# A change to a kernel

A Trainium2 kernel in Tile. Each change is traced through the code before it is run; then its result is given, and at the end why.

## The inputs

From the reference program:

~~~python
kernel_name = 'mk_conv_seq_d4_conv_nhwc256_015a15'
~~~

The reference program's inputs, by name, type and shape:

~~~text
x: float32 [4, 64, 256, 256]
L0_conv_z: float32 [1, 256, 33]
L0_conv_Xw1: float32 [33, 64]
L0_conv_Xb1: float32 [64]
L0_conv_Xw2: float32 [64, 64]
L0_conv_Xb2: float32 [64]
L0_conv_Xw3: float32 [64, 64]
L0_conv_Xb3: float32 [64]
L0_conv_Xwo: float32 [64, 64]
L0_conv_Xfreq: float32 [1, 64]
L0_conv_Yw1: float32 [33, 64]
L0_conv_Yb1: float32 [64]
L0_conv_Yw2: float32 [64, 64]
L0_conv_Yb2: float32 [64]
L0_conv_Yw3: float32 [64, 64]
L0_conv_Yb3: float32 [64]
L0_conv_Ywo: float32 [64, 64]
L0_conv_Yfreq: float32 [1, 64]
L0_conv_bias: float32 [64]
L1_conv_z: float32 [1, 256, 33]
L1_conv_Xw1: float32 [33, 64]
L1_conv_Xb1: float32 [64]
L1_conv_Xw2: float32 [64, 64]
L1_conv_Xb2: float32 [64]
L1_conv_Xw3: float32 [64, 64]
L1_conv_Xb3: float32 [64]
L1_conv_Xwo: float32 [64, 64]
L1_conv_Xfreq: float32 [1, 64]
L1_conv_Yw1: float32 [33, 64]
L1_conv_Yb1: float32 [64]
L1_conv_Yw2: float32 [64, 64]
L1_conv_Yb2: float32 [64]
L1_conv_Yw3: float32 [64, 64]
L1_conv_Yb3: float32 [64]
L1_conv_Ywo: float32 [64, 64]
L1_conv_Yfreq: float32 [1, 64]
L1_conv_bias: float32 [64]
L2_conv_v: float32 [2, 1, 1, 256, 256]
L2_conv_conv_w: float32 [2, 64, 64]
L2_conv_tau: float32 [2, 1, 1, 256, 256]
L3_conv_z: float32 [1, 256, 33]
L3_conv_Xw1: float32 [33, 64]
L3_conv_Xb1: float32 [64]
L3_conv_Xw2: float32 [64, 64]
L3_conv_Xb2: float32 [64]
L3_conv_Xw3: float32 [64, 64]
L3_conv_Xb3: float32 [64]
L3_conv_Xwo: float32 [64, 64]
L3_conv_Xfreq: float32 [1, 64]
L3_conv_Yw1: float32 [33, 64]
L3_conv_Yb1: float32 [64]
L3_conv_Yw2: float32 [64, 64]
L3_conv_Yb2: float32 [64]
L3_conv_Yw3: float32 [64, 64]
L3_conv_Yb3: float32 [64]
L3_conv_Ywo: float32 [64, 64]
L3_conv_Yfreq: float32 [1, 64]
L3_conv_bias: float32 [64]
~~~

## The kernel

This version passes the check below.

~~~python
import math
import numpy as np
import concourse.bass as bass
import concourse.tile as tile
from concourse import mybir
from concourse._compat import with_exitstack
F32 = mybir.dt.float32
F32R = mybir.dt.float32r
AF = mybir.ActivationFunctionType
ALU = mybir.AluOpType
PSUM = bass.MemoryType.PSUM
DRAM = bass.MemoryType.DRAM
B, C, S, EMB, ORD = 4, 64, 256, 33, 64
P = 128
ROW = S + P
GT = 8
BUFS = {"res": 1, "y": 3, "co": 2}
INV_2PI = float(np.float32(1.0 / (2.0 * math.pi)))
MAGIC = float(1.5 * 2.0**23)
C1 = 6.28125
C2 = 2028.0 / 2.0**20
C3 = float(np.float32(2.0 * math.pi - C1 - C2))
PI_IN = float(np.nextafter(np.float32(math.pi), np.float32(0)))
def ap(t, offset, dims):
    return bass.AP(tensor=t.tensor, offset=t.offset + offset, ap=dims)
@with_exitstack
def conv_seq_kernel(ctx, tc, x, fz, fw, bias, decay, haar, haar_row, factors, vt, taut, wmix, out):
    nc = tc.nc
    const = ctx.enter_context(tc.tile_pool(name="const", bufs=1))
    dram = ctx.enter_context(tc.tile_pool(name="dram", bufs=1, space=DRAM))
    hbt = const.tile([P, P], F32, name="hbt")
    hb = const.tile([P, P], F32R, name="hb")
    hbr = const.tile([P, P], F32R, name="hbr")
    hrow = const.tile([P, 2, P], F32, name="hrow")
    nc.sync.dma_start(hbt, haar[0])
    nc.sync.dma_start(hrow, haar_row)
    hsinv, ident = hrow[:, 0, :], hrow[:, 1, :]
    wb = const.tile([P, 2, P], F32, name="wb")
    nc.vector.memset(wb, 0.0)
    for r in range(2):
        nc.sync.dma_start(wb[r * C : (r + 1) * C, r, :], wmix)
    bsb = const.tile([P, 3, C], F32, name="bsb")
    nc.sync.dma_start(bsb, ap(bias, 0, [[0, P], [C, 3], [1, C]]))
    scales = dram.tile([S // 4 // GT, P, 2, GT, 16], F32, name="scales")
    pads = [dram.tile([C, 2, ROW], F32, name=f"pad{layer}") for layer in range(3)]
    with tc.tile_pool(name="filt", bufs=2) as fp, tc.tile_pool(name="fps", bufs=4, space=PSUM) as fps:
        signs = fp.tile([P, P], F32, name="signs", bufs=1)
        nc.sync.dma_start(signs, haar[1])
        nc.scalar.copy(hb, signs)
        nc.scalar.copy(hbr, hbt)
        vts = fp.tile([P, 2, S // 4, 16], F32, name="vts", bufs=1)
        nc.scalar.dma_start(vts[:, 0], vt)
        nc.scalar.dma_start(vts[:, 1], taut)
        fac = fp.tile([P, 2, S // 4, 16], F32, name="fac", bufs=1)
        nc.scalar.dma_start(fac, factors)
        dsb = fp.tile([C, S], F32, name="dsb", bufs=1)
        nc.sync.dma_start(dsb, decay)
        zs, ws = [], []
        for layer in range(3):
            z = fp.tile([EMB, S + 2 * ORD], F32, name=f"z{layer}", tag="z", bufs=3)
            nc.sync.dma_start(z, fz[layer])
            w = fp.tile([ORD, 2, 3 * ORD + 4], F32, name=f"w{layer}", tag="w", bufs=3)
            nc.sync.dma_start(w, fw[layer])
            zs.append(z)
            ws.append(w)
        cur = {}
        both = [(layer, axis) for layer in range(3) for axis in range(2)]
        for step in range(3):
            for layer, axis in both:
                z, w = zs[layer], ws[layer]
                ps = fps.tile([ORD, S], F32, name=f"fp{step}_{layer}_{axis}", tag="fps")
                if step == 0:
                    nc.tensor.matmul(ps, z[:, S + axis * ORD : S + (axis + 1) * ORD], z[:, :S], start=True, stop=True)
                else:
                    nc.tensor.matmul(
                        ps, w[:, axis, (step - 1) * ORD : step * ORD], cur[layer, axis], start=True, stop=True
                    )
                par = 3 * ORD
                u = fp.tile([ORD, S], F32, name=f"u{step}_{layer}_{axis}", tag="u", bufs=3)
                nc.vector.tensor_scalar(
                    u, ps, w[:, axis, par + step : par + step + 1], w[:, axis, par + 3 : par + 4], ALU.add, ALU.mult
                )
                k = fp.tile([ORD, S], F32, name=f"k{step}_{layer}_{axis}", tag="k", bufs=3)
                nc.vector.tensor_scalar(k, u, INV_2PI, MAGIC, ALU.mult, ALU.add)
                nc.vector.tensor_scalar(k, k, -MAGIC, None, ALU.add)
                for c in (C1, C2, C3):
                    nc.vector.scalar_tensor_tensor(u, k, -c, u, ALU.mult, ALU.add)
                nc.vector.tensor_scalar(u, u, PI_IN, -PI_IN, ALU.min, ALU.max)
                h = fp.tile([ORD, S], F32, name=f"h{step}_{layer}_{axis}", tag="h", bufs=12)
                nc.scalar.activation(h, u, AF.Sin)
                cur[layer, axis] = h
        for layer, axis in both:
            w = ws[layer]
            ps = fps.tile([C, S], F32, name=f"fo_{layer}_{axis}", tag="fps")
            nc.tensor.matmul(ps, w[:, axis, 2 * ORD : 3 * ORD], cur[layer, axis], start=True, stop=True)
            f = fp.tile([C, ROW], F32, name=f"f_{layer}_{axis}", tag="f")
            nc.vector.memset(f[:, S:], 0.0)
            nc.vector.scalar_tensor_tensor(
                f[:, :S], ps, 1.0 / (2 * S) if axis == 0 else 1.0, dsb, ALU.mult, ALU.mult
            )
            nc.sync.dma_start(pads[layer][:, axis, :], f)
        for i in range(2):
            nc.vector.tensor_mul(vts[:, i], vts[:, i], fac[:, i])
            nc.sync.dma_start(
                scales[:, :, i].rearrange("n p g j -> p n (g j)"), vts[:, i].rearrange("p (n g) j -> p n (g j)", g=GT)
            )
    zpool = ctx.enter_context(tc.tile_pool(name="zpool", bufs=1))
    tp = ctx.enter_context(tc.tile_pool(name="toep", bufs=5))
    io = ctx.enter_context(tc.tile_pool(name="io", bufs=2))
    mx = ctx.enter_context(tc.tile_pool(name="mx", bufs=2))
    psm = ctx.enter_context(tc.tile_pool(name="psm", bufs=4, space=PSUM))
    psx = ctx.enter_context(tc.tile_pool(name="psx", bufs=2, space=PSUM))
    z = zpool.tile([P, 2, S, C], F32, name="z")
    sd = zpool.tile([P, 8, 2, 2, P], F32, name="sd")
    keep = [dram.tile([C, P, 2, 2, P], F32, name=f"keep{b}") for b in range(B)]
    coef = [dram.tile([2, C, P, S], F32, name=f"coef{b}") for b in range(B)]
    late = dram.tile([B, C, P, 2, S], F32, name="late")
    def toeplitz(layer, c, name):
        t = tp.tile([P, 2, S], F32, name=name, tag="toep")
        nc.sync.dma_start(t, ap(pads[layer], c * 2 * ROW, [[1, P], [ROW, 2], [1, S]]))
        return t
    def bank(name):
        return psm.tile([P, 2, S], F32, name=name, tag="mm")
    def contract(ps, src, t):
        for m in range(2):
            nc.tensor.matmul(ps[:, m, :], src[:, 0, m * P : (m + 1) * P], t[:, ::-1], start=True, stop=False)
            nc.tensor.matmul(ps[:, m, P:], src[:, 1, m * P : (m + 1) * P], t[:, : P - 1 : -1], start=False, stop=True)
    def first(b, st, key, layer, new):
        def run(c):
            s = st[c]
            ps = bank(f"p{new}_{b}_{c}")
            contract(ps, s[key], s[layer][:, 0, :])
            a = io.tile([P, 2, S], F32, name=f"{new}_{b}_{c}", tag="mid")
            nc.scalar.copy(a, ps)
            s[new] = a
        return run
    def second(b, st, key, layer, res, new, tag, ahead=None):
        def run(c):
            s = st[c]
            if ahead is not None:
                s[ahead] = toeplitz(ahead, c, f"t{ahead}_{b}_{c}")
            ps = bank(f"p{new}_{b}_{c}")
            contract(ps, s[key], s[layer][:, 1, :])
            y = io.tile([P, 2, S], F32, name=f"{new}_{b}_{c}", tag=tag, bufs=BUFS[tag])
            nc.vector.scalar_tensor_tensor(y, s[res], bsb[:, layer, c : c + 1], ps, ALU.mult, ALU.add)
            s[new] = y
        return run
    def butterfly(b):
        d = mx.tile([P, 2, C], F32, name=f"bfly_{b}", tag="mag")
        nc.vector.tensor_sub(d, z[:, :, 0, :], z[:, :, 1, :])
        nc.vector.tensor_add(z[:, :, 0, :], z[:, :, 0, :], z[:, :, 1, :])
        nc.vector.tensor_copy(z[:, :, 1, :], d)
    events = []
    def at(tick, place, run, unit):
        events.append((tick, place, len(events), run, unit))
    def stream(stages, ticks):
        for unit, tick in enumerate(ticks):
            for s, stage in enumerate(stages):
                if stage is not None:
                    at(tick + s, -s, stage, unit)
    def convolutions(b, ticks, in_parts=False):
        st = {}
        def load(c):
            xt = io.tile([P, 2, S], F32, name=f"x_{b}_{c}", tag="in", bufs=4)
            nc.sync.dma_start(xt, x[b, c].rearrange("(k p) w -> p k w", p=P))
            st[c] = {"x": xt, 0: toeplitz(0, c, f"t0_{b}_{c}")}
        last_second = second(b, st, "a1", 1, "y0", "y1", "res")
        def pairs(c):
            last_second(c)
            v = st.pop(c)["y1"].rearrange("p k (w e) -> p k w e", e=2)
            t = sd[:, c % 8]
            nc.vector.tensor_add(t[:, :, 0, :], v[:, :, :, 0], v[:, :, :, 1])
            nc.vector.tensor_sub(t[:, :, 1, :], v[:, :, :, 0], v[:, :, :, 1])
            nc.scalar.dma_start(keep[b][c], t)
        def levels(steps):
            def run(n):
                t = sd[:, n % 2 * 4 : n % 2 * 4 + 4]
                for step in steps:
                    v = t[:, :, :, 0, :].rearrange("p c k (w e) -> p (c k) w e", e=2 * step)
                    even, odd = v[:, :, :, 0], v[:, :, :, step]
                    nc.vector.tensor_sub(odd, even, odd)
                    nc.vector.scalar_tensor_tensor(even, even, 2.0, odd, ALU.mult, ALU.subtract)
            return run
        parts = {}
        def split(c):
            w = parts[c] = mx.tile([P, 2, 2, S], F32R, name=f"sp_{b}_{c}", tag="f4")
            t = sd[:, c % 8].rearrange("p k e w -> p k (e w)")
            nc.scalar.copy(w[:, 0], t)
            nc.vector.tensor_tensor(w[:, 1], t, w[:, 0].bitcast(F32), ALU.subtract)
        def down(c):
            ps = bank(f"pz_{b}_{c}")
            flat = "p k w -> p (k w)"
            if in_parts:
                for i in range(2):
                    nc.tensor.matmul(
                        ps.rearrange(flat), hbr, parts[c][:, i].rearrange(flat), start=(i == 0), stop=(i == 1)
                    )
            else:
                nc.tensor.matmul(
                    ps.rearrange(flat), hbt, sd[:, c % 8].rearrange("p k e w -> p (k e w)"), start=True, stop=True
                )
            t = io.tile([P, 2, S], F32, name=f"co_{b}_{c}", tag="co", bufs=BUFS["co"])
            nc.scalar.copy(t, ps)
            nc.sync.dma_start(coef[b][:, c].rearrange("k p w -> p k w"), t)
        stream(
            [load, first(b, st, "x", 0, "a0"), second(b, st, "a0", 0, "x", "y0", "y", ahead=1), first(b, st, "y0", 1, "a1"), pairs],
            ticks,
        )
        for n in range(C // 4):
            end = ticks[4 * n + 3] + 4
            for s, steps in enumerate([(1,), (2, 4), (8, 16, 32, 64)]):
                at(end + 1 + s, 1, levels(steps), n)
            for j in range(4):
                if in_parts:
                    at(end + 3 + j, 2, split, 4 * n + j)
                at(end + 4 + j, 2, down, 4 * n + j)
        return ticks[-1] + 11
    def mixing(b, start, n_act):
        st = {}
        def load(g):
            f = mx.tile([P, 2, S], F32, name=f"f_{b}_{g}", tag="f", bufs=3)
            nc.sync.dma_start(f, coef[b].rearrange("k c p w -> (k c) p w")[:, 2 * g : 2 * g + 2])
            st[g] = {"f": f}
            if g % GT == 0:
                t = mx.tile([P, 2, GT, 16], F32, name=f"vt_{b}_{g}", tag="vt")
                nc.sync.dma_start(t, scales[g // GT])
                st["vt", g // GT] = t
        def scale(g, i):
            return st["vt", g // GT][:, i, g % GT, :]
        def over(g, i, n):
            return scale(g, i)[:, :n].unsqueeze(2).to_broadcast([P, n, C])
        def mix(g):
            f = st[g]["f"]
            ps = psx.tile([P, 2, 2, S], F32, name=f"px_{b}_{g}", tag="mix")
            for q in range(2):
                for h in range(2):
                    nc.tensor.matmul(
                        ps[:, h, q, :],
                        f[:, q, h * P : (h + 1) * P],
                        wb.rearrange("p r n -> p (r n)"),
                        start=True,
                        stop=True,
                    )
            if g == 0:
                one, two = ps[:, :, 0, :P], ps[:, :, 0, P:]
                d = mx.tile([P, 2, P], F32, name=f"d_{b}", tag="mag")
                nc.vector.tensor_copy(d, two)
                nc.vector.tensor_sub(two, one, d)
                nc.vector.tensor_add(one, one, d)
            f4 = mx.tile([P, 16, C], F32, name=f"f4_{b}_{g}", tag="f4")
            px = ps.rearrange("p h q (r i o) -> p (h q r i) o", r=2, i=2)
            n = 16 - n_act
            nc.vector.tensor_tensor(f4[:, :n], px[:, :n], over(g, 0, n), ALU.mult)
            for j in range(n, 16):
                nc.scalar.mul(f4[:, j], px[:, j], scale(g, 0)[:, j : j + 1])
            st[g]["f4"] = f4
        def shrink(g):
            f4 = st[g]["f4"]
            mag = mx.tile([P, 16, C], F32, name=f"mag_{b}_{g}", tag="mag")
            nc.scalar.activation(mag, f4, AF.Abs)
            nc.scalar.activation(f4, f4, AF.Sign)
            nc.vector.tensor_sub(mag, mag, over(g, 1, 16))
            st[g]["mag"] = mag
        def signed(g):
            mag = st[g]["mag"]
            nc.vector.scalar_tensor_tensor(mag, mag, 0.0, st[g]["f4"], ALU.max, ALU.mult)
        def add(g):
            parts = st.pop(g)["mag"].rearrange("p (h r i) o -> p h r i o", h=2, i=2)
            nc.vector.tensor_add(z[:, :, 4 * g : 4 * g + 4, :], parts[:, :, :, 0, :], parts[:, :, :, 1, :])
        for g in range(S // 4):
            at(start + g - 2, 0, load, g)
            for s, stage in enumerate([mix, shrink, signed, add]):
                at(start + g + s, -1 - s, stage, g)
    def inverse(b, start, put_off):
        st = {}
        def fetch(c):
            if c == 0:
                butterfly(b)
            r = mx.tile([P, 2, 2, P], F32, name=f"r_{b}_{c}", tag="f", bufs=3)
            nc.sync.dma_start(r, keep[b][c])
            a = mx.tile([P, 2, 2, P], F32, name=f"zc_{b}_{c}", tag="mag")
            nc.scalar.copy(a, z[:, :, :, c].rearrange("p h (i k) -> p h k i", k=2))
            st[c] = {"r": r, "z": a}
        def rows(c):
            a = st[c]["z"]
            ps = psm.tile([P, 2, 2, P], F32, name=f"pw_{b}_{c}", tag="mm")
            for m in range(2):
                nc.tensor.matmul(ps[:, m, 0, :], a[:, 0, m, :], hsinv, start=True, stop=True)
                nc.tensor.transpose(ps[:, m, 1, :], a[:, 1, m, :], ident)
            w = mx.tile([P, 2, 2, 2, P], F32R, name=f"w_{b}_{c}", tag="f4")
            nc.scalar.copy(w[:, 0], ps)
            nc.vector.tensor_tensor(w[:, 1], ps, w[:, 0].bitcast(F32), ALU.subtract)
            st[c]["w"] = w
            if c not in put_off:
                st[c][2] = toeplitz(2, c, f"t2_{b}_{c}")
        def cols(c):
            ps = psm.tile([P, 2, 2, P], F32, name=f"pu_{b}_{c}", tag="mm")
            flat = "p m e w -> p (m e w)"
            for i in range(2):
                nc.tensor.matmul(
                    ps.rearrange(flat), hb, st[c]["w"][:, i].rearrange(flat), start=(i == 0), stop=(i == 1)
                )
            t = io.tile([P, 2, 2, P], F32, name=f"t_{b}_{c}", tag="res", bufs=BUFS["res"])
            nc.vector.scalar_tensor_tensor(t, st[c]["r"], 0.5, ps, ALU.mult, ALU.add)
            u = io.tile([P, 2, S], F32, name=f"u_{b}_{c}", tag="y", bufs=BUFS["y"])
            v = u.rearrange("p m (w e) -> p m w e", e=2)
            nc.vector.tensor_add(v[:, :, :, 0], t[:, :, 0, :], t[:, :, 1, :])
            nc.vector.tensor_sub(v[:, :, :, 1], t[:, :, 0, :], t[:, :, 1, :])
            st[c]["u"] = u
        ends = last(b, st)
        for c in range(C):
            at(start + c, -1, fetch, c)
            at(start + c + 1, -9, rows, c)
            at(start + c + 2, -8, cols, c)
            if c in put_off:
                at(start + c + 3, -5, lambda c: nc.scalar.dma_start(late[b, c], st.pop(c)["u"]), c)
            else:
                for s, stage in enumerate(ends):
                    at(start + c + 3 + s, s - 7, stage, c)
    def last(b, st):
        return [
            first(b, st, "u", 2, "a3"),
            second(b, st, "a3", 2, "u", "y3", "co"),
            lambda c: nc.scalar.dma_start(out[b, c].rearrange("(k p) w -> p k w", p=P), st.pop(c)["y3"]),
        ]
    def convolution(which, ticks):
        for (b, c), tick in zip(which, ticks):
            st = {}
            def load(c, b=b, st=st):
                u = io.tile([P, 2, S], F32, name=f"v_{b}_{c}", tag="in", bufs=4)
                nc.sync.dma_start(u, late[b, c])
                st[c] = {"u": u, 2: toeplitz(2, c, f"t2_{b}_{c}")}
            for s, stage in enumerate([load, *last(b, st)]):
                at(tick + s, -s, stage, c)
    def spread(begin, end, n=C):
        return [begin + i * (end - begin - 1) // (n - 1) for i in range(n)]
    put_off = range(2, C, 3)
    groups = S // 4
    ready = convolutions(0, range(C), in_parts=True)
    ahead = C
    start = ready + 3
    for b in range(B):
        mixing(b, start, 8 if b + 1 < B else 6)
        end = start + groups + 3
        if b + 1 < B:
            ready = convolutions(b + 1, spread(ahead, end + 2))
        else:
            convolution(
                [(i, c) for i in range(B - 1) for c in sorted(put_off)], spread(start - 2, end + 2, (B - 1) * len(put_off))
            )
        inverse(b, end, put_off if b + 1 < B else ())
        start = max(end + C, ready + 3)
        ahead = start - 3
    for _, _, _, stage, unit in sorted(events, key=lambda e: e[:3]):
        stage(unit)
def _haar_order():
    down = np.zeros((P, 2), np.int64)
    for q in range(2):
        down[0, q] = q
        n = 1
        while n < P:
            down[n : 2 * n, q] = 2 * n + q * n + np.arange(n)
            n *= 2
    local = np.zeros(P, np.int64)
    n = 1
    while n < P:
        length = P // n
        local[length // 2 :: length] = n + np.arange(n)
        n *= 2
    along = np.concatenate([local, P + np.arange(P)])
    return down.reshape(-1), along, local
def _haar_local():
    h = np.zeros((P, P))
    h[0] = 1.0 / 16.0
    n = 1
    while n < P:
        length = P // n
        for i in range(n):
            h[n + i, i * length : i * length + length // 2] = length**-0.5
            h[n + i, i * length + length // 2 : (i + 1) * length] = -(length**-0.5)
        n *= 2
    return h.astype(np.float32)
def _decay():
    t = np.linspace(0.0, 1.0, S)
    deltas = np.linspace(math.log(0.01) / 1.5, math.log(0.01) / 0.3, C)
    return np.exp(-t[None, :] * np.abs(deltas)[:, None]).astype(np.float32)[:, ::-1].copy()
def kernel(**inputs):
    import concourse.bacc as _bacc
    from concourse.bass_utils import run_bass_kernel_spmd as _run
    g = {k: np.asarray(v) for k, v in inputs.items()}
    def lay(a):
        return np.ascontiguousarray(a)
    layers = ("L0", "L1", "L3")
    fz, fw = [], []
    for n in layers:
        fz.append(np.concatenate([g[f"{n}_conv_z"][0, ::-1].T, g[f"{n}_conv_Xw1"], g[f"{n}_conv_Yw1"]], axis=1))
        axes = []
        for a in "XY":
            axes.append(
                np.concatenate(
                    [g[f"{n}_conv_{a}{w}"] for w in ("w2", "w3", "wo")]
                    + [g[f"{n}_conv_{a}{v}"].reshape(ORD, 1) for v in ("b1", "b2", "b3", "freq")],
                    axis=1,
                )
            )
        fw.append(np.stack(axes, axis=1))
    down, along, level = _haar_order()
    def coefficients(a):
        a = a.reshape(2, S, S)[:, down][:, :, along]
        return lay(a.reshape(2, S // 4, 4, 2, P).transpose(4, 1, 3, 2, 0).reshape(P, S // 4, 16))
    local = _haar_local()
    half = (local * np.where(np.arange(P) == 0, math.sqrt(2.0), 1.0)[:, None]).astype(np.float32)
    scaled = (half * np.float32(math.sqrt(0.5)))[level]
    rows = np.repeat(np.abs(local).max(axis=1), 2).reshape(1, S // 4, 1, 4, 1)
    signs = np.sign(local)
    factors = np.stack(
        [
            (rows**power * np.stack([first, np.full(P, second)], axis=1).reshape(P, 1, 2, 1, 1) * np.ones((1, 2))).reshape(
                P, S // 4, 16
            )
            for power, first, second in ((2, np.abs(scaled).max(axis=1), 0.5), (1, np.ones(P), math.sqrt(0.5)))
        ],
        axis=1,
    ).astype(np.float32)
    arrays = {
        "x": lay(g["x"]),
        "fz": lay(np.stack(fz)),
        "fw": lay(np.stack(fw)),
        "bias": lay(np.stack([g[f"{n}_conv_bias"] for n in layers])),
        "decay": _decay(),
        "haar": lay(np.stack([signs.T, signs])),
        "haar_row": lay(np.stack([scaled, np.eye(P, dtype=np.float32)], axis=1)),
        "factors": lay(factors),
        "vt": coefficients(g["L2_conv_v"]),
        "taut": coefficients(g["L2_conv_tau"]),
        "wmix": lay(g["L2_conv_conv_w"].transpose(2, 0, 1).reshape(C, 2 * C)),
    }
    nc = _bacc.Bacc("TRN2", target_bir_lowering=False, num_devices=1)
    args = [
        nc.dram_tensor(f"in_{n}", a.shape, mybir.dt.from_np(a.dtype), kind="ExternalInput").ap()
        for n, a in arrays.items()
    ]
    args.append(nc.dram_tensor("out_y", (B, C, S, S), F32, kind="ExternalOutput").ap())
    with tile.TileContext(nc) as tc:
        conv_seq_kernel(tc, *args)
    r = _run(nc, [{f"in_{n}": a for n, a in arrays.items()}], core_ids=[0])
    return r.results[0]["out_y"]
~~~

## The check

Each version is built for the chip and then run in the instruction-level simulator with its race detector on. The run must end, and the outputs must be finite and agree with the reference within bounds. A version can fail by a data race, a semaphore race, a deadlock, NaN or inf, wrong values, a read of memory that it has not written, or a refusal by the build. The simulator fills memory that was never written with NaN and refuses most reads of bytes that still belong to an earlier tile. Tile gives a tile its slot at its first write; tiles of one tag take their slots in the order in which the code first writes them, while other ready work may be reordered; a deadlock over slots is found when the kernel is built.

## Change 1, to the kernel above

~~~diff
--- before.py
+++ after.py
@@ -343,14 +343,14 @@
         mixing(b, start, 8 if b + 1 < B else 6)
         end = start + groups + 3
         if b + 1 < B:
-            ready = convolutions(b + 1, spread(ahead, end + 2))
+            ready = convolutions(b + 1, spread(ahead, end - 9))
         else:
             convolution(
                 [(i, c) for i in range(B - 1) for c in sorted(put_off)], spread(start - 2, end + 2, (B - 1) * len(put_off))
             )
         inverse(b, end, put_off if b + 1 < B else ())
         start = max(end + C, ready + 3)
-        ahead = start - 3
+        ahead = start - 13
     for _, _, _, stage, unit in sorted(events, key=lambda e: e[:3]):
         stage(unit)
 def _haar_order():
~~~

### Trace

1. The hunk, line by line.
- `spread(ahead, end + 2)` becomes `spread(ahead, end - 9)`: the ticks of `convolutions(b + 1)`, so the code order of tags `in`, `toep`, `mid`, `y`, `res`, `co`, `mm`.
- `ahead = start - 3` becomes `start - 13`: later convolution streams begin ten ticks earlier, beside `inverse` of an earlier image.
- No shape, operand or semaphore changes.

2. Ticks. `convolutions(0)` returns 63+11 = 74, so start = 77 and end = 144. `convolutions(1)` has ticks 64 + i*70//63, the last 134, so ready = 145. Then start = max(208, 148) = 208 and ahead = 195 (it was 205). The next end is 275, so `spread(195, 266)` gives units 0..8 at 195..203 and unit 9 at 205. `inverse(0)` runs `cols(c)` at 146+c, up to 209. The two streams now overlap for about fifteen ticks.

3. Is data order at risk through `sd`? Unit c reuses slot c % 8, and accesses follow code order in `levels` and `down`. For the first group, end = 198+4 = 202, levels are at 203 to 205, and downs at 206 to 209. Unit 8 writes slot 0 in `pairs` at 207, after down(0) at 206. Unit 9 writes slot 1 at 209, after down(1) at 207. Closed here: the sampled rewrites follow their reads.

4. Can the tags hold both streams? Places in a tick order `rows` (-9), `cols` (-8), inverse `first` (-7), inverse `second` (-6), `pairs` (-4), a1 (-3), y0 (-2), a0 (-1), `load` (0). `y` has 3 slots, `res` 1, `mid` 2 and `mm` 4 (one bank each).

5. Tag `y` around tick 199, in code order: u51 and y0_0 (197), u52 and y0_1 (198), u53 (199), y0_2 (199). u53 needs one of y0_0, u52, y0_1 released, even after u51 has gone.
- y0_0 is last read by `pairs(0)` at 199, whose y1_0 is in `res`.
- y0_1 is last read by `pairs(1)` at 200.
- u52 is last read by inverse `second(52)` at 200; 52 is not in `range(2, C, 3)`.

6. Does `pairs(0)` get through? `"res": 1`, and t53 in `cols(53)` comes before y1_0 in code order. t53 is released only when both halves of u53 have read it: `nc.vector.tensor_add(v[:, :, :, 0], t[:, :, 0, :], t[:, :, 1, :])` and the following subtraction. So y1_0 waits for u53, and u53 cannot use y0_0's slot. `pairs(1)` comes still later on `res`. Only u52 could help.

7. Could reordering run `second(52)` early? Its bank must follow earlier `mm` tiles. From `pairs(0)` on, the order is p_y1_0, p_a1_1, p_y0_2, p_a0_3 (tick 199), then pw55, pu54, p_y3_52 (tick 200). There is no inverse `first` at 200, because c = 53 is put off.
- p_y1_0 stays: its result waits for `res`.
- p_a1_1 can drain to a1_1.
- p_y0_2 stays: y0_2 comes after u53 on `y`.
- p_a0_3 needs `mid`.
- pw55 can drain to w.
- pu54 stays: t54 comes after y1_0 on `res`.

8. Does `mid` admit a0_3? The order is a3_52, a1_1, a0_3. The `mid` inputs of a contraction are free once its matmuls have run, so a1_0 and a0_2 need not wait for y1_0 or y0_2. But a3_52 is read by p_y3_52, and a1_1 by p_y1_1 in `pairs(1)`, which lies after p_y3_52. Both slots are occupied, so a0_3 cannot be written and p_a0_3 keeps its bank.

9. The held banks are p_y1_0, p_y0_2, p_a0_3 and pu54: four of `bufs=4`. p_y3_52 would be a fifth. The cycle is u53 → u52's release → p_y3_52 → a bank → y1_0, y0_2, a0_3 or t54 → u53 or p_y3_52. No ready work outside it frees a slot.

10. Does the old schedule have the same cycle? There y0_0 is at 207 and y0_1 at 208, while the last u, c = 63, is at 209. The preceding u62 is put off; its only reader is `nc.scalar.dma_start(late[b, c], st.pop(c)["u"])`, which needs no bank or `mid` slot. u62 can be released for u63. The old overlap therefore escapes.

11. Remaining places: slot sizes do not grow, so space is unchanged. `toep` exceeds five live tiles in code order during the overlap too, but the `y`/`res`/`mm`/`mid` cycle already suffices.

12. Forecast: allocation cannot progress around `inverse(0)` channel 53 and the first units of `convolutions(2)`. This follows from tag order on every schedule and is met at build time, before any value is computed: a deadlock over slots.

Verdict before the run: it deadlocks (chance of passing: 4 in 100).

### Result

The version deadlocked.

~~~text
DeadlockException: Deadlock detected!
Tile vt_1_16_11371 (needed by I-11372, InstDMACopy from kernel.py::226) is waiting for a slot of tag 'vt' of pool 'mx' (bufs=2); all of that tag's slots are held by vt_1_0_10275, vt_1_8_10867.
Tile r_0_57_9921 (needed by I-9922, InstDMACopy from kernel.py::280) is waiting for a slot of tag 'f' of pool 'mx' (bufs=3); all of that tag's slots are held by r_0_54_9715, r_0_55_9788, r_0_56_9856.
Tile u_0_53_9745 (needed by I-9746, InstTensorTensor from kernel.py::307) is waiting for a slot of tag 'y' of pool 'io' (bufs=3); all of that tag's slots are held by u_0_52_9688, y0_2_0_9658, y0_2_1_9713.
Tile y1_2_0_9767 (needed by I-9768, InstTensorScalarPtr from kernel.py::145) is waiting for a slot of tag 'res' of pool 'io' (bufs=1); all of that tag's slots are held by t_0_53_9743.
Tile x_2_6_9932 (needed by I-9933, InstDMACopy from kernel.py::165) is waiting for a slot of tag 'in' of pool 'io' (bufs=4); all of that tag's slots are held by x_2_2_9671, x_2_3_9726, x_2_4_9799, x_2_5_9867.
Tile t0_2_4_9801 (needed by I-9802, InstDMACopy from kernel.py::120) is waiting for a slot of tag 'toep' of pool 'toep' (bufs=5); all of that tag's slots are held by t0_2_3_9728, t1_2_1_9706, t1_2_2_9779, t2_0_52_9632, t2_0_54_9738.
Tile a0_2_3_9797 (needed by I-9798, InstTensorCopy from kernel.py::134) is waiting for a slot of tag 'mid' of pool 'io' (bufs=2); all of that tag's slots are held by a1_2_1_9777, a3_0_52_9753.
Tile zc_0_58_9996 (needed by I-9997, InstTensorCopy from kernel.py::282) is waiting for a slot of tag 'mag' of pool 'mx' (bufs=2); all of that tag's slots are held by zc_0_56_9858, zc_0_57_9923.
Tile py3_0_52_9821 (needed by I-9822, InstMatmult from kernel.py::126) is waiting for a slot of tag 'mm' of pool 'psm' (bufs=4); all of that tag's slots are held by pa0_2_3_9792, pu_0_54_9813, py0_2_2_9781, py1_2_0_9762.
If the tiles on a line above must be live at the same time, raise bufs= for their tag or give some of them another tag.
[cut]
~~~

## Trying a fix

Step 9 found this fault: u_0_53 waits on y0_2_0, u_0_52 and y0_2_1, y1_2_0 on t_0_53, and py3_0_52 on four banks. The line `ahead = start - 13` exposed it. A repair needs a fourth `y` slot within the same space, and consumers written before producers.

~~~diff
--- before.py
+++ after.py
@@ -15,5 +15,5 @@
 ROW = S + P
 GT = 8
-BUFS = {"res": 1, "y": 3, "co": 2}
+BUFS = {"res": 1, "y": 4, "co": 2}
 INV_2PI = float(np.float32(1.0 / (2.0 * math.pi)))
 MAGIC = float(1.5 * 2.0**23)
@@ -162,5 +162,5 @@
         st = {}
         def load(c):
-            xt = io.tile([P, 2, S], F32, name=f"x_{b}_{c}", tag="in", bufs=4)
+            xt = io.tile([P, 2, S], F32, name=f"x_{b}_{c}", tag="in", bufs=3)
             nc.sync.dma_start(xt, x[b, c].rearrange("(k p) w -> p k w", p=P))
             st[c] = {"x": xt, 0: toeplitz(0, c, f"t0_{b}_{c}")}
@@ -311,11 +311,11 @@
         for c in range(C):
             at(start + c, -1, fetch, c)
-            at(start + c + 1, -9, rows, c)
-            at(start + c + 2, -8, cols, c)
+            at(start + c + 1, -5, rows, c)
+            at(start + c + 2, -6, cols, c)
             if c in put_off:
-                at(start + c + 3, -5, lambda c: nc.scalar.dma_start(late[b, c], st.pop(c)["u"]), c)
+                at(start + c + 3, -9, lambda c: nc.scalar.dma_start(late[b, c], st.pop(c)["u"]), c)
             else:
                 for s, stage in enumerate(ends):
-                    at(start + c + 3 + s, s - 7, stage, c)
+                    at(start + c + 3 + s, -7 - s, stage, c)
     def last(b, st):
         return [
@@ -328,5 +328,5 @@
             st = {}
             def load(c, b=b, st=st):
-                u = io.tile([P, 2, S], F32, name=f"v_{b}_{c}", tag="in", bufs=4)
+                u = io.tile([P, 2, S], F32, name=f"v_{b}_{c}", tag="in", bufs=3)
                 nc.sync.dma_start(u, late[b, c])
                 st[c] = {"u": u, 2: toeplitz(2, c, f"t2_{b}_{c}")}
~~~

Per tick, inverse `second` now frees a `u` before `cols` writes the next, so `y` peaks at two `u` and two `y0`, its four slots. `in` needs two of three, and total space is unchanged. `mid` and `toep` still run one tile short: `a0` and `t0` wait about a tick for releases that come before their uses, with banks to spare. A second cycle through those two tags is the main risk, but a small one. Chance of passing: 83 in 100.

The patched version passed the check.

The run confirms that the build orders both streams and that the values agree; the patched version was not run on a chip. The patch cures the fault and keeps both lines of the change. It gives up one `in` slot of load-ahead. "A repair needs a fourth `y` slot" is unproven: no run tested the slots and the new places apart. A third `mid` slot would let a0_2_3 be written and free the bank that py3_0_52 waits for here; no run tried it, and its space was not checked. `toep` is not on the ring that step 9 names.

## Why change 1 failed

The rule: a tag's slots are granted in code order of first writes and kept until the tile's last use, so a tile cannot borrow a slot past an earlier one of its tag, and waits through several tags can close a ring. Before the change, `ahead = start - 3` held the first `y0` back to tick 207, beside only the tail of `inverse(0)`, where u62 needs no bank to be released.

On a chip. The build stops while the instructions are being ordered, so no program exists and nothing reaches a chip.

The trace in hindsight. Steps 5 to 9 decided it and hold; the message confirms the holders they name. Step 10 tests only u62 and u63, though the passing kernel bears its conclusion out. Step 3 sampled units 8 and 9 only; the failing build stopped before any value, and the patched version, with the same convolution ticks and `sd` accesses, passed with right values. Step 11 left `toep` open; the message lists it full, but five slots sufficed in the patched version.

To carry over. When a change moves one software-pipelined stream earlier beside another sharing its tags, list the tiles in code order at the new overlap and check whether full tags wait on one another in a ring, directly or through other tags such as the shared PSUM banks. A one-slot tag is a good place to start. Within a tick, stages that release tiles are best written before stages that take them.
